# A change to a kernel

A Trainium2 kernel in Tile for eight cores. Each change is traced through the code before it is run; then its result is given, and at the end why.

## The inputs

From the reference program:

~~~python
kernel_name = 'mk_sandwich_d2_jaxref_r4_734202'
~~~

The reference program's inputs, by name, type and shape, before any split over the cores:

~~~text
L0_attn_x: bfloat16 [4, 1024, 256]
L0_attn_Wq: bfloat16 [256, 256]
L0_attn_Wk: bfloat16 [256, 256]
L0_attn_Wv: bfloat16 [256, 256]
L0_ffn_theta: bfloat16 [256, 256]
L0_ffn_phi: bfloat16 [256, 256]
L0_ffn_theta_noise: bfloat16 [256, 256]
L0_ffn_phi_noise: bfloat16 [256, 256]
L1_attn_w_qkv: bfloat16 [3, 16, 16, 256]
L1_attn_w_o: bfloat16 [256, 256]
L1_ffn_w1_w: bfloat16 [1024, 256]
L1_ffn_w1_s: bfloat16 [1024]
L1_ffn_w2_w: bfloat16 [1024, 256]
L1_ffn_w2_s: bfloat16 [1024]
L1_ffn_h1_w: bfloat16 [1024, 1024]
L1_ffn_h1_s: bfloat16 [1024]
L1_ffn_h2_w: bfloat16 [1024, 1024]
L1_ffn_h2_s: bfloat16 [1024]
L1_ffn_w3_w: bfloat16 [256, 1024]
L1_ffn_w3_s: bfloat16 [256]
~~~

## The kernel

This version passes the check below.

~~~python
import math
import ml_dtypes
import numpy as np
import concourse.bass as bass
import concourse.tile as tile
from concourse import mybir
BF = mybir.dt.bfloat16
F32 = mybir.dt.float32
ACT = mybir.ActivationFunctionType
ALU = mybir.AluOpType
AX = mybir.AxisListType
GROUPS = [list(range(8))]
EPS = 1e-5
ALL8 = ("core_a", "core_b", "hbm")
def input_shard_spec():
    return {
        "L0_attn_x": (("core_a", "core_b"), None, None),
        "L1_ffn_w1_w": (ALL8, None),
        "L1_ffn_w2_w": (ALL8, None),
        "L1_ffn_h1_w": (ALL8, None),
        "L1_ffn_h2_w": (ALL8, None),
        "L1_ffn_w3_w": (None, ALL8),
    }
def const_table():
    t = np.zeros((2, 128, 192), np.float32)
    i = np.arange(128)
    q = np.arange(64)
    for j in range(2):
        ok = (i[None, :] <= i[:, None]) if j == 1 else (i[None, :] < i[:, None])
        t[j, :, 0:128] = np.where(ok, 0.0, -1e30)
        t[j, 0:64, 128:192] = q[:, None] <= q[None, :]
        t[j, 64:128, 128:192] = (q[:, None] <= q[None, :]) if j == 1 else (q[:, None] < q[None, :])
    return t.astype(ml_dtypes.bfloat16)
def static_table():
    t = np.zeros((128, 264), np.float32)
    i = np.arange(128)
    t[:, 0:128] = np.eye(128)
    t[:, 128:256] = np.where(i[None, :] <= i[:, None], 0.0, -1e30)
    t[:, 256:264] = i[:, None] // 16 == np.arange(8)[None, :]
    return t.astype(ml_dtypes.bfloat16)
def kernel(tc, ins, outs):
    nc = tc.nc
    out = outs[0]
    V, S, P, G, D = nc.vector, nc.scalar, nc.tensor, nc.gpsimd, nc.sync
    with (
        tc.sbuf_pool(name="cst", bufs=1) as cst,
        tc.sbuf_pool(name="wk", bufs=2) as wk,
        tc.psum_pool(name="ps", bufs=1) as ps,
    ):
        def psA(shape, dt=F32, name="pa"):
            return ps.tile(shape, dt, name=name, tag="pa", bufs=2)
        def psS(shape, dt=F32, name="pS"):
            return ps.tile(shape, dt, name=name, tag="pS", bufs=2)
        def copy(eng, out, in_):
            (eng.copy if eng is S else eng.tensor_copy)(out=out, in_=in_)
        jd = D.partition_id() % 2
        pid_v = V.partition_id()
        jv = pid_v % 2
        jp = P.partition_id() % 2
        ctab = nc.inline_tensor(const_table(), name="ctab")
        stab = nc.inline_tensor(static_table(), name="stab")
        xb = cst.tile([128, 4, 2, 256], BF, name="xb")
        x_src = ins["L0_attn_x"][0].rearrange("(w p two) d -> p w two d", p=128, two=2)
        CS = cst.tile([128, 264], BF, name="CS")
        for w in range(2):
            D.dma_start(out=xb[:, 2 * w:2 * w + 2], in_=x_src[:, 2 * w:2 * w + 2])
            if w == 0:
                D.dma_start(out=CS[:], in_=stab[:])
        ang = [cst.tile([128, 2, 512], BF, name=f"ang{n}") for n in range(2)]
        D.dma_start(out=ang[1][:, 0], in_=ins["L0_ffn_phi"].rearrange("(b p) d -> p b d", p=128))
        D.dma_start(out=ang[1][:, 1], in_=ins["L0_ffn_phi_noise"].rearrange("(b p) d -> p b d", p=128))
        C = cst.tile([128, 192], BF, name="C")
        D.dma_start(out=C[:], in_=ctab[bass.ds(jd, 1)].rearrange("o p c -> (o p) c"))
        ident = CS[:, 0:128]
        mbias = [CS[:, 128:256], C[:, 0:128]]
        hmask = CS[:, 256:264]
        mask01 = C[:, 128:192]
        def load(nm, src, shape, eng, dt=BF):
            t = cst.tile(shape, dt, name=nm)
            eng.dma_start(out=t[:], in_=src)
            return t
        e0 = cst.tile([128, 4096], BF, name="e0", tag="hs1")
        e1 = cst.tile([128, 4096], BF, name="e1", tag="hs0")
        wqk_n = e1[:, 0:1024].rearrange("p (n b d) -> p n b d", n=2, b=2)
        S.dma_start(out=wqk_n[:, 0], in_=ins["L0_attn_Wq"].rearrange("(b p) d -> p b d", p=128))
        S.dma_start(out=wqk_n[:, 1], in_=ins["L0_attn_Wk"].rearrange("(b p) d -> p b d", p=128))
        S.dma_start(out=ang[0][:, 0], in_=ins["L0_ffn_theta"].rearrange("(b p) d -> p b d", p=128))
        S.dma_start(out=ang[0][:, 1], in_=ins["L0_ffn_theta_noise"].rearrange("(b p) d -> p b d", p=128))
        wv_n = load("wv_n", ins["L0_attn_Wv"].rearrange("(b p) d -> p b d", p=128), [128, 2, 256], S)
        wqkv_n = e1[:, 2048:3584].rearrange("p (b m) -> p b m", b=6)
        D.dma_start(out=wqkv_n, in_=ins["L1_attn_w_qkv"].rearrange("q h k m -> (q h k) m").rearrange("(b p) m -> p b m", p=128))
        wo_n = load("wo_n", ins["L1_attn_w_o"].rearrange("(b p) d -> p b d", p=128), [128, 2, 256], D)
        w12_n = cst.tile([128, 2, 256], BF, name="w12_n")
        D.dma_start(out=w12_n[:, 0], in_=ins["L1_ffn_w1_w"][:])
        D.dma_start(out=w12_n[:, 1], in_=ins["L1_ffn_w2_w"][:])
        h_n = cst.tile([128, 2, 1024], BF, name="h_n")
        D.dma_start(out=h_n[:, 0], in_=ins["L1_ffn_h1_w"][:])
        D.dma_start(out=h_n[:, 1], in_=ins["L1_ffn_h2_w"][:])
        w3_n = load("w3_n", ins["L1_ffn_w3_w"].rearrange("(b p) i -> p b i", p=128), [128, 2, 128], D)
        scal = cst.tile([128, 4, 8], F32, name="scal")
        for n, k in enumerate(["w1_s", "w2_s", "h1_s", "h2_s"]):
            G.dma_start(out=scal[:, n], in_=ins["L1_ffn_" + k].rearrange("(b p) -> p b", p=128))
        s3 = cst.tile([128, 2], F32, name="s3")
        G.dma_start(out=s3[:], in_=ins["L1_ffn_w3_s"].rearrange("(b p) -> p b", p=128))
        epsb = cst.tile([128, 1], F32, name="epsb")
        V.memset(epsb[:], EPS)
        csT = cst.tile([128, 2, 512], BF, name="csT")
        MAGIC = 12582912.0
        bia = cst.tile([128, 2], F32, name="bia")
        G.memset(bia[:, 0:1], 0.25)
        G.memset(bia[:, 1:2], MAGIC)
        S.preload_act_table_set("silu_and_others")
        turn = []
        for n in range(2):
            a = wk.tile([128, 512], F32, name="ang_a", tag="f2k", bufs=4)
            u = wk.tile([128, 512], F32, name="ang_u", tag="f2k", bufs=4)
            G.tensor_tensor(out=a[:], in0=ang[n][:, 0], in1=ang[n][:, 1], op=ALU.add)
            S.activation(out=a[:], in_=a[:], func=ACT.Identity, scale=1.0 / (2 * math.pi), bias=bia[:, 0:1] if n == 0 else 0.0)
            S.activation(out=u[:], in_=a[:], func=ACT.Identity, bias=bia[:, 1:2])
            turn.append((a, u))
        def trig():
            for n, (a, u) in enumerate(turn):
                V.scalar_tensor_tensor(out=a[:], in0=u[:], scalar=-MAGIC, in1=a[:], op0=ALU.add, op1=ALU.subtract)
                if n == 0:
                    S.activation(out=u[:], in_=a[:], func=ACT.Sin, scale=-6.283185)
                    G.tensor_scalar(out=csT[:, :, 0:256], in0=u[:].rearrange("p (b o) -> p b o", b=2), scalar1=-1.0, scalar2=None, op0=ALU.add)
                else:
                    sin1 = S.activation(out=csT[:, :, 256:512], in_=a[:].rearrange("p (b o) -> p b o", b=2), func=ACT.Sin, scale=-6.283185)
            return sin1
        def mean_var(src, mv):
            st = wk.tile([128, 6], F32, name="st", tag="st", bufs=8)
            V.bn_stats(out=st[:], in_=src)
            V.bn_aggr(out=mv, in_=st[:])
        def rstd_of(var, n, eps=True):
            r = wk.tile([128, n], F32, name="rstd", tag="rstd", bufs=8)
            S.activation(out=r[:], in_=var, func=ACT.Ln, bias=epsb[:] if eps else 0.0)
            S.activation(out=r[:], in_=r[:], func=ACT.Exp, scale=-0.5)
            return r
        def rstd_newton(var, n, nm):
            v = cst.tile([128, n], F32, name="nv" + nm)
            y = cst.tile([128, n], F32, name="ny" + nm)
            t = cst.tile([128, n], F32, name="nt" + nm)
            V.tensor_scalar(out=v[:], in0=var, scalar1=EPS, scalar2=None, op0=ALU.add)
            V.tensor_scalar(out=t[:].bitcast(mybir.dt.int32), in0=v[:].bitcast(mybir.dt.int32), scalar1=1, scalar2=None, op0=ALU.arith_shift_right)
            V.tensor_scalar(out=y[:].bitcast(mybir.dt.int32), in0=t[:].bitcast(mybir.dt.int32), scalar1=-1, scalar2=0x5F3759DF, op0=ALU.mult, op1=ALU.add)
            for _ in range(2):
                V.scalar_tensor_tensor(out=t[:], in0=y[:], scalar=-0.5, in1=y[:], op0=ALU.mult, op1=ALU.mult)
                V.tensor_tensor(out=t[:], in0=t[:], in1=v[:], op=ALU.mult)
                V.scalar_tensor_tensor(out=y[:], in0=t[:], scalar=1.5, in1=y[:], op0=ALU.add, op1=ALU.mult)
            return y
        def transpose_group(blocks, dst, eng):
            pt = psA([128, len(blocks), 128], BF, name="wtp")
            for i, b in enumerate(blocks):
                P.transpose(out=pt[:, i], in_=b, identity=ident)
            copy(eng, dst, pt[:])
        wqkT = e1[:, 1024:2048].rearrange("p (n b d) -> p n b d", n=2, b=2)
        for n in range(2):
            transpose_group([wqk_n[:, n, ib, 128 * db:128 * (db + 1)] for db in range(2) for ib in range(2)],
                            wqkT[:, n].rearrange("p a (b q) -> p (a b) q", b=2), S)
        A = cst.tile([128, 2, 256], BF, name="A")
        for ib in range(2):
            pA = psA([128, 256])
            for db in range(2):
                P.matmul(out=pA[:], lhsT=wqkT[:, 0, db, 128 * ib:128 * (ib + 1)], rhs=wqkT[:, 1, db], start=db == 0, stop=db == 1)
            S.mul(out=A[:, ib], in_=pA[:], mul=1.0 / 16)
        xn = e0[:, 0:2048].rearrange("p (w s d) -> p w s d", s=2, w=4)
        xnT = e0[:, 2048:4096].rearrange("p (k s q) -> p k s q", k=2, s=2)
        for hf in range(2):
            mv0 = cst.tile([128, 4, 2], F32, name=f"mv0{hf}")
            for i in range(4):
                mean_var(xb[:, 2 * hf + i // 2, i % 2], mv0[:, i])
            r0 = rstd_newton(mv0[:, :, 1], 4, str(hf))
            for i in range(4):
                V.tensor_scalar(out=xn[:, 2 * hf + i // 2, i % 2], in0=xb[:, 2 * hf + i // 2, i % 2],
                                scalar1=mv0[:, i, 0:1], scalar2=r0[:, i:i + 1], op0=ALU.subtract, op1=ALU.mult)
            for s in range(2):
                transpose_group([xn[:, 2 * hf + w, s, 128 * k:128 * (k + 1)] for k in range(2) for w in range(2)],
                                xnT[:, :, s, 256 * hf:256 * hf + 256].rearrange("p k (w q) -> p k w q", w=2).rearrange("p k w q -> p k w q"), S)
        sin1 = trig()
        GT = cst.tile([128, 2, 512], BF, name="GT")
        for hf in range(2):
            for jb in range(2):
                pG = psA([128, 256], name="pG")
                for ib in range(2):
                    P.matmul(out=pG[:], lhsT=A[:, ib, 128 * jb:128 * (jb + 1)],
                             rhs=xnT[:, ib, bass.ds(jp, 1), 256 * hf:256 * (hf + 1)].rearrange("p o q -> p (o q)"), start=ib == 0, stop=ib == 1)
                copy(S if jb else V, GT[:, jb, 256 * hf:256 * (hf + 1)], pG[:])
        def centre(dst, src, eng, nm):
            for b in range(2):
                mv = cst.tile([128, 2], F32, name=f"cm_{nm}{b}")
                mean_var(src[b], mv[:])
                eng.tensor_scalar(out=dst[b], in0=src[b], scalar1=mv[:, 0:1], scalar2=None, op0=ALU.subtract)
        wv = cst.tile([128, 2, 256], BF, name="wv")
        centre([wv[:, b] for b in range(2)], [wv_n[:, b] for b in range(2)], G, "wv")
        def post_ln(src, res, dst, var_extra=None):
            mv = wk.tile([128, 2], F32, name="mv", tag="mv", bufs=8)
            mean_var(src, mv[:])
            if var_extra is not None:
                V.tensor_tensor(out=mv[:, 1:2], in0=mv[:, 1:2], in1=var_extra, op=ALU.add)
            r = rstd_of(mv[:, 1:2], 1, eps=var_extra is None)
            V.scalar_tensor_tensor(out=dst, in0=src, scalar=r[:], in1=res, op0=ALU.mult, op1=ALU.add)
        def pre_norm_T(x, dst, eng):
            mv = wk.tile([128, 2], F32, name="mvp", tag="mv", bufs=8)
            mean_var(x, mv[:])
            r = rstd_of(mv[:, 1:2], 1)
            xnb = wk.tile([128, 256], BF, name="xnb", tag="xnb", bufs=3)
            V.tensor_scalar(out=xnb[:], in0=x, scalar1=mv[:, 0:1], scalar2=r[:], op0=ALU.subtract, op1=ALU.mult)
            transpose_group([xnb[:, 128 * k:128 * (k + 1)] for k in range(2)], dst, eng)
        x2 = [cst.tile([128, 256], F32, name=f"x2_{t}") for t in range(4)]
        x2kv = [cst.tile([128, 2, 2, 2, 64], BF, name=f"x2kv{t}") for t in range(4)]
        xs = [cst.tile([128, 2, 128], BF, name=f"xs{t}") for t in range(4)]
        xall = [cst.tile([128, 8, 256], BF, name=f"xall{t}") for t in range(4)]
        with tc.issue_after(sin1.ins):
            S.preload_act_table_set("natural_log_exp_and_others")
        def layer0(t):
            nk = 128 * (t + 1)
            sp = psS([128, 2, 512])
            for s in range(2):
                for k in range(2):
                    P.matmul(out=sp[:, s, 0:nk], lhsT=GT[:, k, 128 * t:128 * (t + 1)], rhs=xnT[:, k, s, 0:nk], start=k == 0, stop=k == 1)
                    if k == 0:
                        P.matmul(out=sp[:, s, nk - 128:nk], lhsT=ident, rhs=mbias[s], start=False, stop=False, skip_group_check=True)
            nm = wk.tile([128, 1], F32, name="nm", bufs=4)
            V.tensor_reduce(out=nm[:], in_=sp[:, :, 0:nk], axis=AX.XY, op=ALU.max, negate=True)
            yield
            pr = wk.tile([128, 2, 512], BF, name="pr")
            sm = wk.tile([128, 1], F32, name="sm", bufs=4)
            with tc.issue_after(sin1.ins):
                S.activation(out=pr[:, :, 0:nk], in_=sp[:, :, 0:nk], func=ACT.Exp, bias=nm[:], accum_out=sm[:])
            yield
            prT = wk.tile([128, 2, 4, 128], BF, name="prT")
            for s in range(2):
                transpose_group([pr[:, s, 128 * w:128 * (w + 1)] for w in range(t + 1)], prT[:, s, 0:t + 1], V if s else S)
            yield
            U = wk.tile([128, 2, 128], BF, name="U")
            pu = psA([128, 2, 128], name="pu")
            for db in range(2):
                for s in range(2):
                    for w in range(t + 1):
                        P.matmul(out=pu[:, db], lhsT=xn[:, w, s, 128 * db:128 * (db + 1)], rhs=prT[:, s, w],
                                 start=(s == 0 and w == 0), stop=(s == 1 and w == t))
            copy(S, U[:], pu[:])
            yield
            py = ps.tile([128, 256], F32, name="py", tag="acc", bufs=2)
            for db in range(2):
                P.matmul(out=py[:], lhsT=U[:, db], rhs=wv[:, db], start=db == 0, stop=db == 1)
            se = wk.tile([128, 1], F32, name="se", bufs=4)
            V.tensor_scalar(out=se[:], in0=sm[:], scalar1=sm[:], scalar2=EPS, op0=ALU.mult, op1=ALU.mult)
            x1 = wk.tile([128, 256], F32, name="x1", bufs=4)
            post_ln(py[:], xb[:, t, bass.ds(jv, 1)].rearrange("p o d -> p (o d)"), x1[:], var_extra=se[:])
            yield
            x1T = wk.tile([128, 2, 128], BF, name="x1T", bufs=2)
            pre_norm_T(x1[:], x1T[:], S)
            yield
            pf = psS([128, 512], name="pf")
            for k in range(2):
                P.matmul(out=pf[:], lhsT=x1T[:, k], rhs=csT[:, k], start=k == 0, stop=k == 1)
            sq = wk.tile([128, 512], F32, name="sq", tag="f2k", bufs=4)
            S.activation(out=sq[:], in_=pf[:], func=ACT.Square)
            z = wk.tile([128, 256], F32, name="z")
            V.scalar_tensor_tensor(out=z[:], in0=sq[:, 0:256], scalar=2.0 ** -60, in1=sq[:, 256:512], op0=ALU.max, op1=ALU.add)
            S.activation(out=z[:], in_=z[:], func=ACT.Ln)
            S.activation(out=z[:], in_=z[:], func=ACT.Exp, scale=0.5)
            yield
            mv = wk.tile([128, 2], F32, name="mvz", tag="mv", bufs=8)
            mean_var(z[:], mv[:])
            r = rstd_of(mv[:, 1:2], 1)
            x2s = wk.tile([128, 256], F32, name="x2s", bufs=3)
            V.scalar_tensor_tensor(out=x2s[:], in0=z[:], scalar=r[:], in1=x1[:], op0=ALU.mult, op1=ALU.add)
            sh = wk.tile([128, 1], F32, name="sh", bufs=4)
            G.tensor_tensor(out=sh[:], in0=mv[:, 0:1], in1=r[:], op=ALU.mult)
            G.tensor_scalar(out=x2[t][:], in0=x2s[:], scalar1=sh[:], scalar2=None, op0=ALU.subtract)
            yield
            pre_norm_T(x2s[:], xs[t][:], S)
            with tc.collective(replica_groups=GROUPS, shared_outs=[xall[t][:]], sems=1, stream=f"xc{t}") as cc:
                inc = cc.remote_dma_broadcast_einops(
                    xall[t][:], xs[t][:].rearrange("p k q -> p (k q)"), remote_sem=cc.sems[0], repeat="R p f -> S p R f")
                cc.wait_inc(cc.sems[0], inc, acquire=[xall[t][:]])
            V.tensor_copy(out=x2kv[t][:, :, :, 0], in_=xs[t][:].rearrange("p k (b q) -> p k b q", b=2))
            yield
            V.tensor_copy(out=x2kv[t][:, :, :, 1],
                          in_=xall[t][:].rearrange("p (a j) f -> p a j f", j=2)[:, bass.ds(pid_v // 2, 1), bass.ds(1 - jv, 1)].rearrange("p a j (k b q) -> p (a j k) b q", k=2, b=2))
            yield
        def staggered(gens):
            n = 0
            live = dict(enumerate(gens))
            while live:
                for t in list(live):
                    if t <= n:
                        try:
                            next(live[t])
                        except StopIteration:
                            del live[t]
                n += 1
        staggered([layer0(t) for t in range(4)])
        wqkvT = cst.tile([128, 2, 768], BF, name="wqkvT")
        woT = cst.tile([128, 2, 256], BF, name="woT")
        wo_c = cst.tile([128, 2, 256], BF, name="wo_c")
        send = cst.tile([128, 22, 128], BF, name="send")
        wall = cst.tile([128, 8, 22, 128], BF, name="wall")
        for k in range(2):
            transpose_group([wqkv_n[:, b, 128 * k:128 * (k + 1)] for b in range(6)],
                            wqkvT[:, k].rearrange("p (b q) -> p b q", b=6), V)
            transpose_group([wo_n[:, b, 128 * k:128 * (k + 1)] for b in range(2)],
                            wo_c[:, k].rearrange("p (b q) -> p b q", b=2), V)
        centre([woT[:, b] for b in range(2)], [wo_c[:, b] for b in range(2)], G, "wo")
        w3_s = cst.tile([128, 2, 128], BF, name="w3_s")
        for b in range(2):
            G.tensor_scalar(out=w3_s[:, b], in0=w3_n[:, b], scalar1=s3[:, b:b + 1], scalar2=None, op0=ALU.mult)
        transpose_group([w12_n[:, n, 128 * k:128 * (k + 1)] for n in range(2) for k in range(2)], send[:, 0:4], V)
        transpose_group([h_n[:, 0, 128 * k:128 * (k + 1)] for k in range(8)], send[:, 4:12], V)
        transpose_group([h_n[:, 1, 128 * k:128 * (k + 1)] for k in range(8)], send[:, 12:20], V)
        w3_c = cst.tile([128, 2, 128], BF, name="w3_c")
        transpose_group([w3_s[:, b] for b in range(2)], w3_c[:], V)
        mv3 = cst.tile([128, 2], F32, name="mv3")
        mean_var(w3_c[:].rearrange("p b q -> p (b q)"), mv3[:])
        G.tensor_scalar(out=send[:, 20:22], in0=w3_c[:], scalar1=mv3[:, 0:1], scalar2=None, op0=ALU.subtract)
        with tc.collective(replica_groups=GROUPS, shared_outs=[wall[:]], sems=1, stream="wc") as cc:
            inc = cc.remote_dma_broadcast_einops(
                wall[:].rearrange("p r b q -> p r (b q)"), send[:].rearrange("p b q -> p (b q)"), remote_sem=cc.sems[0], repeat="R p f -> S p R f")
            cc.wait_inc(cc.sems[0], inc, acquire=[wall[:]])
        hm = cst.tile([128, 8, 128], BF, name="hm")
        G.tensor_copy(out=hm[:], in_=hmask.unsqueeze(2).to_broadcast([128, 8, 128]))
        peh = [cst.tile([128, 8, 128], BF, name=f"peh{n}") for n in range(2)]
        for n in range(2):
            G.memset(peh[n][:], 0.0)
        kT = [cst.tile([128, 2, 2, 128], BF, name=f"kT{t}") for t in range(4)]
        va = [cst.tile([128, 2, 16, 17], BF, name=f"va{t}") for t in range(4)]
        for t in range(4):
            G.memset(va[t][:], 1.0)
        x3 = [cst.tile([128, 256], F32, name=f"x3_{t}") for t in range(4)]
        x3T = cst.tile([128, 2, 512], BF, name="x3T")
        qms = {}
        def qkv(t):
            pq = psA([128, 2, 128], name="pq")
            for T in range(2):
                for k in range(2):
                    P.matmul(out=pq[:, T], lhsT=wqkvT[:, k, 128 * T:128 * (T + 1)], rhs=xs[t][:, k], start=k == 0, stop=k == 1)
            qs = wk.tile([128, 2, 128], BF, name="qs")
            V.tensor_scalar(out=qs[:], in0=pq[:], scalar1=0.25, scalar2=None, op0=ALU.mult)
            qms[t] = qm = wk.tile([128, 2, 8, 128], BF, name="qm")
            for T in range(2):
                V.tensor_tensor(out=qm[:, T], in0=hm[:], in1=qs[:, T].unsqueeze(1).to_broadcast([128, 8, 128]), op=ALU.mult)
            pk = psA([128, 2, 256], name="pk")
            for T in range(2):
                for k in range(2):
                    P.matmul(out=pk[:, T], lhsT=wqkvT[:, k, 256 + 128 * T:256 + 128 * (T + 1)],
                             rhs=x2kv[t][:, k].rearrange("p b s q -> p (b s q)"), start=k == 0, stop=k == 1)
            copy(V, kT[t][:].rearrange("p T b q -> p T (b q)"), pk[:])
            pv = psA([128, 2, 256], name="pv")
            for b in range(2):
                for k in range(2):
                    P.matmul(out=pv[:, b], lhsT=x2kv[t][:, k, b].rearrange("p s q -> p (s q)"), rhs=wqkvT[:, k, 512:768], start=k == 0, stop=k == 1)
            copy(V, va[t][:, :, :, 0:16], pv[:].rearrange("p b (h c) -> p b h c", c=16))
        def attend(t, acc, hooks):
            qm = qms[t]
            units = [(kb, T) for kb in range(2 * t + 2) for T in range(2)]
            pend = []
            def scores(kb, T):
                half = kb == 2 * t + 1
                q0 = 64 if half else 0
                sp = psS([128, 8, 128], name="sp")
                for g in range(2):
                    P.matmul(out=sp[:, 4 * g:4 * g + 4, q0:128], lhsT=kT[kb // 2][:, T, kb % 2],
                             rhs=qm[:, T, 4 * g:4 * g + 4, q0:128], start=True, stop=True)
                pe = peh[T] if half else wk.tile([128, 8, 128], BF, name="pe", bufs=4)
                S.activation(out=pe[:, :, q0:128], in_=sp[:, :, q0:128], func=ACT.Exp)
                if kb >= 2 * t:
                    V.tensor_tensor(out=pe[:, :, q0:q0 + 64], in0=pe[:, :, q0:q0 + 64],
                                    in1=mask01.unsqueeze(1).to_broadcast([128, 8, 64]), op=ALU.mult)
                return pe
            def values(kb, T, pe):
                for h in range(8):
                    P.matmul(out=acc[:, 8 * T + h], lhsT=pe[:, h], rhs=va[kb // 2][:, kb % 2, 8 * T + h],
                             start=kb == 0 and T == 0 and h == 0, stop=kb == 2 * t + 1, skip_group_check=True)
            for n, (kb, T) in enumerate(units):
                pend.append((kb, T, scores(kb, T)))
                if len(pend) > 1:
                    values(*pend.pop(0))
                if n in hooks:
                    hooks[n]()
            values(*pend.pop(0))
        def finish_a(t, acc):
            rc = wk.tile([128, 16], F32, name="rc")
            V.reciprocal(out=rc[:], in_=acc[:, :, 16])
            at = wk.tile([128, 16, 16], BF, name="at")
            V.tensor_tensor(out=at[:], in0=acc[:, :, 0:16], in1=rc[:].unsqueeze(2).to_broadcast([128, 16, 16]), op=ALU.mult)
            return at[:].rearrange("p h c -> p (h c)")
        def finish_b(t, atf):
            aT = wk.tile([128, 2, 128], BF, name="aT")
            transpose_group([atf[:, 128 * k:128 * (k + 1)] for k in range(2)], aT[:], V)
            po = psA([128, 256], name="po")
            for k in range(2):
                P.matmul(out=po[:], lhsT=aT[:, k], rhs=woT[:, k], start=k == 0, stop=k == 1)
            post_ln(po[:], x2[t][:], x3[t][:])
        def finish_c(t):
            pre_norm_T(x3[t][:], x3T[:, :, 128 * t:128 * (t + 1)], V)
        qkv(0)
        qkv(1)
        prev = None
        for t in range(4):
            acc = ps.tile([128, 16, 17], F32, name="acc", tag="acc", bufs=2)
            hooks = {}
            if t:
                hooks[0] = lambda t=t, a=prev: finish_b(t - 1, a)
                hooks[2] = lambda t=t: finish_c(t - 1)
                if t < 3:
                    hooks[3] = lambda t=t: qkv(t + 1)
            attend(t, acc, hooks)
            prev = finish_a(t, acc)
        finish_b(3, prev)
        finish_c(3)
        hs = [cst.tile([128, 8, 512], BF, name=f"h{n}", tag=f"hs{n % 2}") for n in range(3)]
        for r in range(8):
            pp = psS([128, 2, 512], name="p12")
            for n in range(2):
                for k in range(2):
                    P.matmul(out=pp[:, n], lhsT=wall[:, r, 2 * n + k], rhs=x3T[:, k], start=k == 0, stop=k == 1)
            a = wk.tile([128, 512], F32, name="silu", tag="f2k", bufs=4)
            S.activation(out=a[:], in_=pp[:, 0], func=ACT.Silu, scale=scal[:, 0, r:r + 1])
            V.scalar_tensor_tensor(out=hs[0][:, r], in0=pp[:, 1], scalar=scal[:, 1, r:r + 1], in1=a[:], op0=ALU.mult, op1=ALU.mult)
        for n in range(2):
            for r in range(8):
                p1 = psA([128, 512], name="ph")
                for k in range(8):
                    P.matmul(out=p1[:], lhsT=wall[:, r, 4 + 8 * n + k], rhs=hs[n][:, k], start=k == 0, stop=k == 7)
                last = S.activation(out=hs[n + 1][:, r], in_=p1[:], func=ACT.Gelu, scale=scal[:, 2 + n, r:r + 1])
        gat = [cst.tile([128, 8, 256], BF, name=f"gat{t}") for t in range(4)]
        with tc.issue_after(last.ins):
            S.preload_act_table_set("natural_log_exp_and_others")
        for t in range(4):
            pf = psA([128, 256], name="pf3")
            for k in range(8):
                P.matmul(out=pf[:], lhsT=hs[2][:, k, 128 * t:128 * (t + 1)], rhs=wall[:, k, 20:22].rearrange("p b q -> p (b q)"), start=k == 0, stop=k == 7)
            o = wk.tile([128, 256], BF, name="o", bufs=4)
            post_ln(pf[:], x3[t][:], o[:])
            with tc.collective(replica_groups=GROUPS, shared_outs=[gat[t][:]], sems=1, stream=f"gc{t}") as cc:
                inc = cc.remote_dma_broadcast_einops(gat[t][:], o[:], remote_sem=cc.sems[0], repeat="R p f -> S p R f")
                cc.wait_inc(cc.sems[0], inc, acquire=[gat[t][:]])
            dst = out.rearrange("b (w p two) d -> w p b two d", p=128, two=2)[t]
            (D if t % 2 == 0 else S).dma_start(out=dst.rearrange("p b two d -> p (b two) d") if False else dst, in_=gat[t][:].rearrange("p (b two) d -> p b two d", two=2))
~~~

## The check

Each version is built for the chip and then run in the instruction-level simulator with its race detector on. The run must end, and the outputs must be finite and agree with the reference within bounds. A version can fail by a data race, a semaphore race, a deadlock, NaN or inf, wrong values, a read of memory that it has not written, or a refusal by the build. The simulator fills memory that was never written with NaN and refuses most reads of bytes that still belong to an earlier tile. Tile gives a tile its slot at its first write; tiles of one tag take their slots in the order in which the code first writes them, while other ready work may be reordered; a deadlock over slots is found when the kernel is built. The race detector takes semaphore waits and drains, with what follows from them, as order. Queue order serves between TensorE's matmuls and transposes, except in the row-tile case below; on another engine it does not order a compute instruction's write after an earlier compute instruction's read, whatever the distance. It also counts as data races, when nothing orders them, two engines on one PSUM bank and 32-partition quadrant, reads included; two matmuls from different row tiles of one tiling mode into one bank and quadrant; and two Pool instructions in which different Q7 cores both read or both write the same 16 partitions, the cores being counted from each operand's start partition. A wait on an engine's compute instruction covers its earlier compute instructions. Most reads of SBUF or PSUM bytes last written under another tensor's name are refused, padding included.

## Change 1, to the kernel above

~~~diff
--- before.py
+++ after.py
@@ -48,7 +48,7 @@
         tc.psum_pool(name="ps", bufs=1) as ps,
     ):
         def psA(shape, dt=F32, name="pa"):
-            return ps.tile(shape, dt, name=name, tag="pa", bufs=2)
+            return ps.tile(shape, dt, name=name, tag="pa", bufs=3)
         def psS(shape, dt=F32, name="pS"):
             return ps.tile(shape, dt, name=name, tag="pS", bufs=2)
         def copy(eng, out, in_):
@@ -57,6 +57,7 @@
         pid_v = V.partition_id()
         jv = pid_v % 2
         jp = P.partition_id() % 2
+        jg = G.partition_id() % 2
         ctab = nc.inline_tensor(const_table(), name="ctab")
         stab = nc.inline_tensor(static_table(), name="stab")
         xb = cst.tile([128, 4, 2, 256], BF, name="xb")
@@ -97,11 +98,6 @@
         D.dma_start(out=h_n[:, 0], in_=ins["L1_ffn_h1_w"][:])
         D.dma_start(out=h_n[:, 1], in_=ins["L1_ffn_h2_w"][:])
         w3_n = load("w3_n", ins["L1_ffn_w3_w"].rearrange("(b p) i -> p b i", p=128), [128, 2, 128], D)
-        scal = cst.tile([128, 4, 8], F32, name="scal")
-        for n, k in enumerate(["w1_s", "w2_s", "h1_s", "h2_s"]):
-            G.dma_start(out=scal[:, n], in_=ins["L1_ffn_" + k].rearrange("(b p) -> p b", p=128))
-        s3 = cst.tile([128, 2], F32, name="s3")
-        G.dma_start(out=s3[:], in_=ins["L1_ffn_w3_s"].rearrange("(b p) -> p b", p=128))
         epsb = cst.tile([128, 1], F32, name="epsb")
         V.memset(epsb[:], EPS)
         csT = cst.tile([128, 2, 512], BF, name="csT")
@@ -114,10 +110,18 @@
         for n in range(2):
             a = wk.tile([128, 512], F32, name="ang_a", tag="f2k", bufs=4)
             u = wk.tile([128, 512], F32, name="ang_u", tag="f2k", bufs=4)
-            G.tensor_tensor(out=a[:], in0=ang[n][:, 0], in1=ang[n][:, 1], op=ALU.add)
+            add = G.tensor_tensor(out=a[:], in0=ang[n][:, 0], in1=ang[n][:, 1], op=ALU.add)
             S.activation(out=a[:], in_=a[:], func=ACT.Identity, scale=1.0 / (2 * math.pi), bias=bia[:, 0:1] if n == 0 else 0.0)
             S.activation(out=u[:], in_=a[:], func=ACT.Identity, bias=bia[:, 1:2])
             turn.append((a, u))
+        xo = cst.tile([128, 4, 256], BF, name="xo")
+        scal = cst.tile([128, 4, 8], F32, name="scal")
+        s3 = cst.tile([128, 2], F32, name="s3")
+        with tc.issue_after(add.ins):
+            G.tensor_copy(out=xo[:], in_=xb[:, :, bass.ds(jg, 1)].rearrange("p w o d -> p w (o d)"))
+            G.dma_start(out=s3[:], in_=ins["L1_ffn_w3_s"].rearrange("(b p) -> p b", p=128))
+            for n, k in enumerate(["w1_s", "w2_s", "h1_s", "h2_s"]):
+                G.dma_start(out=scal[:, n], in_=ins["L1_ffn_" + k].rearrange("(b p) -> p b", p=128))
         def trig():
             for n, (a, u) in enumerate(turn):
                 V.scalar_tensor_tensor(out=a[:], in0=u[:], scalar=-MAGIC, in1=a[:], op0=ALU.add, op1=ALU.subtract)
@@ -136,16 +140,16 @@
             S.activation(out=r[:], in_=var, func=ACT.Ln, bias=epsb[:] if eps else 0.0)
             S.activation(out=r[:], in_=r[:], func=ACT.Exp, scale=-0.5)
             return r
-        def rstd_newton(var, n, nm):
-            v = cst.tile([128, n], F32, name="nv" + nm)
-            y = cst.tile([128, n], F32, name="ny" + nm)
-            t = cst.tile([128, n], F32, name="nt" + nm)
-            V.tensor_scalar(out=v[:], in0=var, scalar1=EPS, scalar2=None, op0=ALU.add)
-            V.tensor_scalar(out=t[:].bitcast(mybir.dt.int32), in0=v[:].bitcast(mybir.dt.int32), scalar1=1, scalar2=None, op0=ALU.arith_shift_right)
+        def rstd_newton(var, n, eps=True):
+            v, y, t = (wk.tile([128, n], F32, name="nw" + c, tag="nw" + c, bufs=4) for c in "vyt")
+            if eps:
+                V.tensor_scalar(out=v[:], in0=var, scalar1=EPS, scalar2=None, op0=ALU.add)
+                var = v[:]
+            V.tensor_scalar(out=t[:].bitcast(mybir.dt.int32), in0=var.bitcast(mybir.dt.int32), scalar1=1, scalar2=None, op0=ALU.arith_shift_right)
             V.tensor_scalar(out=y[:].bitcast(mybir.dt.int32), in0=t[:].bitcast(mybir.dt.int32), scalar1=-1, scalar2=0x5F3759DF, op0=ALU.mult, op1=ALU.add)
             for _ in range(2):
                 V.scalar_tensor_tensor(out=t[:], in0=y[:], scalar=-0.5, in1=y[:], op0=ALU.mult, op1=ALU.mult)
-                V.tensor_tensor(out=t[:], in0=t[:], in1=v[:], op=ALU.mult)
+                V.tensor_tensor(out=t[:], in0=t[:], in1=var, op=ALU.mult)
                 V.scalar_tensor_tensor(out=y[:], in0=t[:], scalar=1.5, in1=y[:], op0=ALU.add, op1=ALU.mult)
             return y
         def transpose_group(blocks, dst, eng):
@@ -169,7 +173,7 @@
             mv0 = cst.tile([128, 4, 2], F32, name=f"mv0{hf}")
             for i in range(4):
                 mean_var(xb[:, 2 * hf + i // 2, i % 2], mv0[:, i])
-            r0 = rstd_newton(mv0[:, :, 1], 4, str(hf))
+            r0 = rstd_newton(mv0[:, :, 1], 4)
             for i in range(4):
                 V.tensor_scalar(out=xn[:, 2 * hf + i // 2, i % 2], in0=xb[:, 2 * hf + i // 2, i % 2],
                                 scalar1=mv0[:, i, 0:1], scalar2=r0[:, i:i + 1], op0=ALU.subtract, op1=ALU.mult)
@@ -192,17 +196,17 @@
                 eng.tensor_scalar(out=dst[b], in0=src[b], scalar1=mv[:, 0:1], scalar2=None, op0=ALU.subtract)
         wv = cst.tile([128, 2, 256], BF, name="wv")
         centre([wv[:, b] for b in range(2)], [wv_n[:, b] for b in range(2)], G, "wv")
-        def post_ln(src, res, dst, var_extra=None):
+        def post_ln(src, res, dst, var_extra=None, rstd=rstd_of):
             mv = wk.tile([128, 2], F32, name="mv", tag="mv", bufs=8)
             mean_var(src, mv[:])
             if var_extra is not None:
                 V.tensor_tensor(out=mv[:, 1:2], in0=mv[:, 1:2], in1=var_extra, op=ALU.add)
-            r = rstd_of(mv[:, 1:2], 1, eps=var_extra is None)
+            r = rstd(mv[:, 1:2], 1, eps=var_extra is None)
             V.scalar_tensor_tensor(out=dst, in0=src, scalar=r[:], in1=res, op0=ALU.mult, op1=ALU.add)
-        def pre_norm_T(x, dst, eng):
+        def pre_norm_T(x, dst, eng, rstd=rstd_of):
             mv = wk.tile([128, 2], F32, name="mvp", tag="mv", bufs=8)
             mean_var(x, mv[:])
-            r = rstd_of(mv[:, 1:2], 1)
+            r = rstd(mv[:, 1:2], 1)
             xnb = wk.tile([128, 256], BF, name="xnb", tag="xnb", bufs=3)
             V.tensor_scalar(out=xnb[:], in0=x, scalar1=mv[:, 0:1], scalar2=r[:], op0=ALU.subtract, op1=ALU.mult)
             transpose_group([xnb[:, 128 * k:128 * (k + 1)] for k in range(2)], dst, eng)
@@ -241,13 +245,13 @@
                                  start=(s == 0 and w == 0), stop=(s == 1 and w == t))
             copy(S, U[:], pu[:])
             yield
-            py = ps.tile([128, 256], F32, name="py", tag="acc", bufs=2)
+            py = ps.tile([128, 256], F32, name="py", tag="pa", bufs=3)
             for db in range(2):
                 P.matmul(out=py[:], lhsT=U[:, db], rhs=wv[:, db], start=db == 0, stop=db == 1)
             se = wk.tile([128, 1], F32, name="se", bufs=4)
             V.tensor_scalar(out=se[:], in0=sm[:], scalar1=sm[:], scalar2=EPS, op0=ALU.mult, op1=ALU.mult)
             x1 = wk.tile([128, 256], F32, name="x1", bufs=4)
-            post_ln(py[:], xb[:, t, bass.ds(jv, 1)].rearrange("p o d -> p (o d)"), x1[:], var_extra=se[:])
+            post_ln(py[:], xo[:, t], x1[:], var_extra=se[:])
             yield
             x1T = wk.tile([128, 2, 128], BF, name="x1T", bufs=2)
             pre_norm_T(x1[:], x1T[:], S)
@@ -281,7 +285,7 @@
             V.tensor_copy(out=x2kv[t][:, :, :, 1],
                           in_=xall[t][:].rearrange("p (a j) f -> p a j f", j=2)[:, bass.ds(pid_v // 2, 1), bass.ds(1 - jv, 1)].rearrange("p a j (k b q) -> p (a j k) b q", k=2, b=2))
             yield
-        def staggered(gens):
+        def staggered(gens, extra):
             n = 0
             live = dict(enumerate(gens))
             while live:
@@ -292,29 +296,40 @@
                         except StopIteration:
                             del live[t]
                 n += 1
-        staggered([layer0(t) for t in range(4)])
+                next(extra, None)
         wqkvT = cst.tile([128, 2, 768], BF, name="wqkvT")
         woT = cst.tile([128, 2, 256], BF, name="woT")
         wo_c = cst.tile([128, 2, 256], BF, name="wo_c")
         send = cst.tile([128, 22, 128], BF, name="send")
         wall = cst.tile([128, 8, 22, 128], BF, name="wall")
-        for k in range(2):
-            transpose_group([wqkv_n[:, b, 128 * k:128 * (k + 1)] for b in range(6)],
-                            wqkvT[:, k].rearrange("p (b q) -> p b q", b=6), V)
-            transpose_group([wo_n[:, b, 128 * k:128 * (k + 1)] for b in range(2)],
-                            wo_c[:, k].rearrange("p (b q) -> p b q", b=2), V)
-        centre([woT[:, b] for b in range(2)], [wo_c[:, b] for b in range(2)], G, "wo")
         w3_s = cst.tile([128, 2, 128], BF, name="w3_s")
-        for b in range(2):
-            G.tensor_scalar(out=w3_s[:, b], in0=w3_n[:, b], scalar1=s3[:, b:b + 1], scalar2=None, op0=ALU.mult)
-        transpose_group([w12_n[:, n, 128 * k:128 * (k + 1)] for n in range(2) for k in range(2)], send[:, 0:4], V)
-        transpose_group([h_n[:, 0, 128 * k:128 * (k + 1)] for k in range(8)], send[:, 4:12], V)
-        transpose_group([h_n[:, 1, 128 * k:128 * (k + 1)] for k in range(8)], send[:, 12:20], V)
         w3_c = cst.tile([128, 2, 128], BF, name="w3_c")
-        transpose_group([w3_s[:, b] for b in range(2)], w3_c[:], V)
-        mv3 = cst.tile([128, 2], F32, name="mv3")
-        mean_var(w3_c[:].rearrange("p b q -> p (b q)"), mv3[:])
-        G.tensor_scalar(out=send[:, 20:22], in0=w3_c[:], scalar1=mv3[:, 0:1], scalar2=None, op0=ALU.subtract)
+        def wtp(blocks, dst, eng):
+            pt = ps.tile([128, len(blocks), 128], BF, name="wtp2", tag="acc", bufs=1)
+            for i, b in enumerate(blocks):
+                P.transpose(out=pt[:, i], in_=b, identity=ident)
+            copy(eng, dst, pt[:])
+        def weights():
+            for k in range(2):
+                wtp([wqkv_n[:, b, 128 * k:128 * (k + 1)] for b in range(6)], wqkvT[:, k].rearrange("p (b q) -> p b q", b=6), S if k else V)
+                yield
+            wtp([wo_n[:, b, 128 * k:128 * (k + 1)] for k in range(2) for b in range(2)],
+                wo_c[:].rearrange("p k (b q) -> p (k b) q", b=2), S)
+            centre([woT[:, b] for b in range(2)], [wo_c[:, b] for b in range(2)], G, "wo")
+            yield
+            wtp([w12_n[:, n, 128 * k:128 * (k + 1)] for n in range(2) for k in range(2)], send[:, 0:4], V)
+            yield
+            for n in range(2):
+                wtp([h_n[:, n, 128 * k:128 * (k + 1)] for k in range(8)], send[:, 4 + 8 * n:12 + 8 * n], V if n else S)
+                yield
+            for b in range(2):
+                G.tensor_scalar(out=w3_s[:, b], in0=w3_n[:, b], scalar1=s3[:, b:b + 1], scalar2=None, op0=ALU.mult)
+            wtp([w3_s[:, b] for b in range(2)], w3_c[:], S)
+            mv3 = cst.tile([128, 2], F32, name="mv3")
+            mean_var(w3_c[:].rearrange("p b q -> p (b q)"), mv3[:])
+            G.tensor_scalar(out=send[:, 20:22], in0=w3_c[:], scalar1=mv3[:, 0:1], scalar2=None, op0=ALU.subtract)
+            yield
+        staggered([layer0(t) for t in range(4)], weights())
         with tc.collective(replica_groups=GROUPS, shared_outs=[wall[:]], sems=1, stream="wc") as cc:
             inc = cc.remote_dma_broadcast_einops(
                 wall[:].rearrange("p r b q -> p r (b q)"), send[:].rearrange("p b q -> p (b q)"), remote_sem=cc.sems[0], repeat="R p f -> S p R f")
@@ -329,8 +344,9 @@
         for t in range(4):
             G.memset(va[t][:], 1.0)
         x3 = [cst.tile([128, 256], F32, name=f"x3_{t}") for t in range(4)]
-        x3T = cst.tile([128, 2, 512], BF, name="x3T")
+        x3T = [cst.tile([128, 2, 128], BF, name=f"x3T{t}") for t in range(4)]
         qms = {}
+        last_exp = [None]
         def qkv(t):
             pq = psA([128, 2, 128], name="pq")
             for T in range(2):
@@ -364,7 +380,7 @@
                     P.matmul(out=sp[:, 4 * g:4 * g + 4, q0:128], lhsT=kT[kb // 2][:, T, kb % 2],
                              rhs=qm[:, T, 4 * g:4 * g + 4, q0:128], start=True, stop=True)
                 pe = peh[T] if half else wk.tile([128, 8, 128], BF, name="pe", bufs=4)
-                S.activation(out=pe[:, :, q0:128], in_=sp[:, :, q0:128], func=ACT.Exp)
+                last_exp[0] = S.activation(out=pe[:, :, q0:128], in_=sp[:, :, q0:128], func=ACT.Exp)
                 if kb >= 2 * t:
                     V.tensor_tensor(out=pe[:, :, q0:q0 + 64], in0=pe[:, :, q0:q0 + 64],
                                     in1=mask01.unsqueeze(1).to_broadcast([128, 8, 64]), op=ALU.mult)
@@ -386,20 +402,20 @@
             at = wk.tile([128, 16, 16], BF, name="at")
             V.tensor_tensor(out=at[:], in0=acc[:, :, 0:16], in1=rc[:].unsqueeze(2).to_broadcast([128, 16, 16]), op=ALU.mult)
             return at[:].rearrange("p h c -> p (h c)")
-        def finish_b(t, atf):
+        def finish_b(t, atf, rstd=rstd_of):
             aT = wk.tile([128, 2, 128], BF, name="aT")
             transpose_group([atf[:, 128 * k:128 * (k + 1)] for k in range(2)], aT[:], V)
             po = psA([128, 256], name="po")
             for k in range(2):
                 P.matmul(out=po[:], lhsT=aT[:, k], rhs=woT[:, k], start=k == 0, stop=k == 1)
-            post_ln(po[:], x2[t][:], x3[t][:])
-        def finish_c(t):
-            pre_norm_T(x3[t][:], x3T[:, :, 128 * t:128 * (t + 1)], V)
+            post_ln(po[:], x2[t][:], x3[t][:], rstd=rstd)
+        def finish_c(t, rstd=rstd_of):
+            pre_norm_T(x3[t][:], x3T[t][:], V, rstd=rstd)
         qkv(0)
         qkv(1)
         prev = None
         for t in range(4):
-            acc = ps.tile([128, 16, 17], F32, name="acc", tag="acc", bufs=2)
+            acc = ps.tile([128, 16, 17], F32, name="acc", tag="acc", bufs=1)
             hooks = {}
             if t:
                 hooks[0] = lambda t=t, a=prev: finish_b(t - 1, a)
@@ -408,34 +424,53 @@
                     hooks[3] = lambda t=t: qkv(t + 1)
             attend(t, acc, hooks)
             prev = finish_a(t, acc)
-        finish_b(3, prev)
-        finish_c(3)
+        with tc.issue_after(last_exp[0].ins):
+            S.preload_act_table_set("silu_and_others")
         hs = [cst.tile([128, 8, 512], BF, name=f"h{n}", tag=f"hs{n % 2}") for n in range(3)]
+        def gate(r, t0, t1):
+            pp = psS([128, 2, 512], name="p12")
+            c0, c1 = 128 * t0, 128 * t1
+            for n in range(2):
+                for t in range(t0, t1):
+                    for k in range(2):
+                        P.matmul(out=pp[:, n, 128 * t:128 * t + 128], lhsT=wall[:, r, 2 * n + k], rhs=x3T[t][:, k], start=k == 0, stop=k == 1)
+            a = wk.tile([128, 512], F32, name="silu", tag="f2k", bufs=4)
+            S.activation(out=a[:, c0:c1], in_=pp[:, 0, c0:c1], func=ACT.Silu, scale=scal[:, 0, r:r + 1])
+            V.scalar_tensor_tensor(out=hs[0][:, r, c0:c1], in0=pp[:, 1, c0:c1], scalar=scal[:, 1, r:r + 1], in1=a[:, c0:c1], op0=ALU.mult, op1=ALU.mult)
         for r in range(8):
-            pp = psS([128, 2, 512], name="p12")
-            for n in range(2):
-                for k in range(2):
-                    P.matmul(out=pp[:, n], lhsT=wall[:, r, 2 * n + k], rhs=x3T[:, k], start=k == 0, stop=k == 1)
-            a = wk.tile([128, 512], F32, name="silu", tag="f2k", bufs=4)
-            S.activation(out=a[:], in_=pp[:, 0], func=ACT.Silu, scale=scal[:, 0, r:r + 1])
-            V.scalar_tensor_tensor(out=hs[0][:, r], in0=pp[:, 1], scalar=scal[:, 1, r:r + 1], in1=a[:], op0=ALU.mult, op1=ALU.mult)
-        for n in range(2):
-            for r in range(8):
-                p1 = psA([128, 512], name="ph")
-                for k in range(8):
-                    P.matmul(out=p1[:], lhsT=wall[:, r, 4 + 8 * n + k], rhs=hs[n][:, k], start=k == 0, stop=k == 7)
-                last = S.activation(out=hs[n + 1][:, r], in_=p1[:], func=ACT.Gelu, scale=scal[:, 2 + n, r:r + 1])
+            gate(r, 0, 3)
+            if r == 0:
+                finish_b(3, prev, rstd=rstd_newton)
+                finish_c(3, rstd=rstd_newton)
+        for r in range(8):
+            gate(r, 3, 4)
+        def hidden(n, r, c0, c1):
+            p1 = psA([128, 512], name="ph")
+            for k in range(8):
+                P.matmul(out=p1[:, c0:c1], lhsT=wall[:, r, 4 + 8 * n + k], rhs=hs[n][:, k, c0:c1], start=k == 0, stop=k == 7)
+            return S.activation(out=hs[n + 1][:, r, c0:c1], in_=p1[:, c0:c1], func=ACT.Gelu, scale=scal[:, 2 + n, r:r + 1])
         gat = [cst.tile([128, 8, 256], BF, name=f"gat{t}") for t in range(4)]
-        with tc.issue_after(last.ins):
-            S.preload_act_table_set("natural_log_exp_and_others")
-        for t in range(4):
-            pf = psA([128, 256], name="pf3")
+        def last(t, rstd):
+            pf = ps.tile([128, 256], F32, name="pf3", tag="acc", bufs=1)
             for k in range(8):
                 P.matmul(out=pf[:], lhsT=hs[2][:, k, 128 * t:128 * (t + 1)], rhs=wall[:, k, 20:22].rearrange("p b q -> p (b q)"), start=k == 0, stop=k == 7)
             o = wk.tile([128, 256], BF, name="o", bufs=4)
-            post_ln(pf[:], x3[t][:], o[:])
+            post_ln(pf[:], x3[t][:], o[:], rstd=rstd)
             with tc.collective(replica_groups=GROUPS, shared_outs=[gat[t][:]], sems=1, stream=f"gc{t}") as cc:
                 inc = cc.remote_dma_broadcast_einops(gat[t][:], o[:], remote_sem=cc.sems[0], repeat="R p f -> S p R f")
                 cc.wait_inc(cc.sems[0], inc, acquire=[gat[t][:]])
             dst = out.rearrange("b (w p two) d -> w p b two d", p=128, two=2)[t]
-            (D if t % 2 == 0 else S).dma_start(out=dst.rearrange("p b two d -> p (b two) d") if False else dst, in_=gat[t][:].rearrange("p (b two) d -> p b two d", two=2))
+            (D if t % 2 == 0 else S).dma_start(out=dst, in_=gat[t][:].rearrange("p (b two) d -> p b two d", two=2))
+        for r in range(8):
+            hidden(0, r, 0, 512)
+        todo = []
+        for t0, t1 in ((0, 2), (2, 3), (3, 4)):
+            for r in range(8):
+                g = hidden(1, r, 128 * t0, 128 * t1)
+                if r == 0:
+                    for t in todo:
+                        last(t, rstd_newton)
+            todo = range(t0, t1)
+        with tc.issue_after(g.ins):
+            S.preload_act_table_set("natural_log_exp_and_others")
+        last(3, rstd_of)
~~~

### Trace

1. The diff, hunk by hunk.
 - `psA` goes from `bufs=2` to `bufs=3` on PSUM tag `pa`.
 - `jg = G.partition_id() % 2` is a new Pool register value.
 - The `scal` and `s3` loads move behind `add`. A new SBUF tile `xo` [128, 4, 256] BF is filled by a Pool copy from `xb`.
 - `rstd_newton` takes its three tiles from `wk` (tags `nwv`, `nwy`, `nwt`, `bufs=4`) instead of six `cst` tiles.
 - `post_ln` and `pre_norm_T` gain an `rstd` argument.
 - `py` moves from tag `acc` to `pa`, and its residual is read from `xo`.
 - `weights()` becomes a generator stepped by `staggered`, and its transposes use `wtp2` on tag `acc`, `bufs=1`.
 - `x3T` becomes four tiles of [128, 2, 128].
 - `acc` drops to `bufs=1`.
 - `gate`, `hidden` and `last` work on column ranges, a `silu_and_others` preload is added after attention's last exp, and the last `natural_log_exp_and_others` preload moves.

2. PSUM banks. `pa` holds at most 2 KiB: [8, 128] BF no longer uses it, but `pk` [2, 256] F32 is 2048 bytes. That gives 3 banks. `pS` is [2, 512] F32, two banks in each of two slots, giving 4. `acc` is one bank, since `wtp2` with eight blocks is 8·128·2 = 2048 bytes and `acc` is 1088. The sum is 8 of 8, so PSUM fits exactly.

3. Can the single `acc` slot deadlock? Each `wtp2` is freed by its own `copy`. Attention's `acc` is freed by `finish_a(t, acc)`, which the code places before the next `attend`. `pf3` is freed inside `post_ln`. No release needs a later `acc` tile, so no cycle closes.

4. Can `py` block `pa`? It is released by the `scalar_tensor_tensor` of `post_ln`, in the same segment, and that needs `sm`, `se`, `xo` and `r` but no other `pa` tile. No cycle here either.

5. Does `weights()` finish? Its yields number 2 + 1 + 1 + 2 + 1 = 7. A `layer0` has 10 yields, hence 11 calls of `next`; t=3 starts at n=3 and ends at n=13. That is 14 trips, so `next(extra, None)` runs all seven parts before the `wc` collective reads `send`. The merged `wo` transpose lists k outside b, matching `"p k (b q) -> p (k b) q"`.

6. Who writes `xo` before `post_ln` reads it? The line `G.tensor_copy(out=xo[:], in_=xb[:, :, bass.ds(jg, 1)]...)` covers all four windows under that name. Source and destination are SBUF, legal for Pool, and both views have shape [128, 4, 256]. `s3` and `scal` are still loaded before use in code order.

7. Accumulation in `gate`. For r=0 the loop writes `pp[:, 0, 0:128]` with k=0 and k=1, then 128:256, then 256:384. Each `start` clears the flags of the whole bank, but the earlier group is already complete. The Trainium skill's PSUM page says that only bits are cleared, not data. Columns 384:512 are neither written nor read on this trip; `gate(r, 3, 4)` writes and reads exactly that range in a fresh tile.

8. Column ranges in the tail. Trips are (0,2), (2,3), (3,4). At the second trip's r=0, `last(0)` and `last(1)` read columns 0:256 of `hs[2]`, written for all r on the first trip. `last(2)` follows on the third, and `last(3, rstd_of)` at the end. `hs[2]` takes tag `hs0` from `hs[0]`, whose last readers are the `hidden(0, r, 0, 512)` calls, issued earlier.

9. Newton values. All calls have `eps=True`, because none passes `var_extra` with `rstd_newton`. `v` is therefore always written before the bitcast read. The arithmetic is unchanged.

10. SBUF growth is `xo` at 2048 bytes, plus 3·4·32 = 384 for the `wk` Newton tags, less 6·32 = 192. That is +2240; four `x3T` tiles equal the old one. Is there room? The large users make a byte sum necessary, padding tiles to 32 bytes.

11. `cst` before the change, running total.
 - `xb` 4096, `CS` 544, `ang` 4096, `C` 384, `hs0`+`hs1` 16384: 25504.
 - `wv_n`, `wo_n`, `w12_n` 3072, `h_n` 4096, `w3_n` 512: 33184.
 - `scal`, `s3`, `epsb` 192, `csT` 2048, `bia` 32, Newton 192, `A` 1024, `mv0` 64, `GT` 2048, `wv` 1024, `cm_wv` 64: 39872.
 - `x2` 4096, `x2kv` 4096, `xs` 2048, `xall` 16384: 66496.
 - `wqkvT` 3072, `woT`+`wo_c` 2048, `cm_wo` 64, `send` 5632, `wall` 45056: 122368.
 - `w3_s`, `w3_c`, `mv3` 1056, `hm` 2048, `peh` 4096, `kT` 4096, `va` 4352, `x3` 4096, `x3T` 2048, `gat` 16384: 160544.

12. `wk` before: `f2k` 8192, `st`+`rstd`+`mv` 768, `xnb` 1536, `pr` 4096, `prT` 4096, `U` 1024, `x1` 4096, `x1T` 1024, `z` 2048, `x2s` 3072, `nm`+`sm`+`se`+`sh` 512, `qs` 1024, `qm` 8192, `pe` 8192, `rc` 128, `at` 1024, `aT` 1024, `o` 2048. The sum is 52096.

13. Before the change the total is 160544 + 52096 = 212640. The Trainium skill's SBUF page gives 224 KiB active less 16 KiB of descriptor scratch, about 208 KiB, or 212992 bytes. The passing code fits with 352 bytes left, which agrees with it building. After the change the total is 212640 + 2240 = 214880, which is 1888 bytes over. Could padding account for the excess? The pads of the small tiles come to roughly 1.3 KiB, so the unpadded total is over as well.

14. Both pools stay open for the whole kernel, and each tag keeps its slots; `xo` has its own tag in `cst` and shares with nothing. `xb` also keeps its space.

15. Weighing: slots, banks, accumulation, coverage and column ranges all close. The one fault found is space: `xo` costs 2048 bytes where about 352 remain. It would be met at allocation, before any instruction runs. The page's "about 208 KiB" leaves some doubt on the exact limit. The forecast is a refusal by the build for lack of SBUF.

Verdict before the run: the build refuses it (chance of passing: 24 in 100).

### Result

The version was refused by the build.

~~~text
ValueError: Not enough space for pool "wk" with 51.25 kb per partition, max_allocated=0 in MemoryType.SB. There was 49.25 kb per partition left
Pool allocated at kernel.py:59
~~~

## Trying a fix

Steps 13 and 15 found this: pool "wk" needs 51.25 kb, step 12's 52096 plus 384 bytes, but 49.25 kb is left, so 2 kb is missing. `xo` can take dead `ang[0]`'s slot; `GT` in `ang[1]`'s adds margin, since 2 kb alone only reaches equality.

~~~diff
--- before.py
+++ after.py
@@ -68,5 +68,5 @@
             if w == 0:
                 D.dma_start(out=CS[:], in_=stab[:])
-        ang = [cst.tile([128, 2, 512], BF, name=f"ang{n}") for n in range(2)]
+        ang = [cst.tile([128, 2, 512], BF, name=f"ang{n}", tag=f"ag{n}") for n in range(2)]
         D.dma_start(out=ang[1][:, 0], in_=ins["L0_ffn_phi"].rearrange("(b p) d -> p b d", p=128))
         D.dma_start(out=ang[1][:, 1], in_=ins["L0_ffn_phi_noise"].rearrange("(b p) d -> p b d", p=128))
@@ -115,5 +115,5 @@
             S.activation(out=u[:], in_=a[:], func=ACT.Identity, bias=bia[:, 1:2])
             turn.append((a, u))
-        xo = cst.tile([128, 4, 256], BF, name="xo")
+        xo = cst.tile([128, 4, 256], BF, name="xo", tag="ag0")
         scal = cst.tile([128, 4, 8], F32, name="scal")
         s3 = cst.tile([128, 2], F32, name="s3")
@@ -182,5 +182,5 @@
                                 xnT[:, :, s, 256 * hf:256 * hf + 256].rearrange("p k (w q) -> p k w q", w=2).rearrange("p k w q -> p k w q"), S)
         sin1 = trig()
-        GT = cst.tile([128, 2, 512], BF, name="GT")
+        GT = cst.tile([128, 2, 512], BF, name="GT", tag="ag1")
         for hf in range(2):
             for jb in range(2):
~~~

All four tiles are 2048 bytes, so two shared slots save 4096 and leave about 2 kb spare. The last readers of `ang` are the two Pool adds, which precede the first writes of `xo` and `GT` in the code and need neither, so no slot cycle closes. `xo` and `GT` are written in full before use. The remaining risk is a second fault in the reordered tail or the single `acc` slot, hidden until now by the refusal. Chance of passing: 82 in 100.

The patched version passed the check.

The pass confirms that 4096 bytes recovered are enough; the patched version was not run on a chip. The patch cures the fault and keeps the whole change. It gives up little: the first write of `xo` now waits for the first Pool add, and that of `GT` for the second. Whether the `xo` hunk alone suffices was not run. Another place to mend would be `hm`, also 2048 bytes and written later, in `ang[1]`'s slot; that was not run either.

## Why change 1 failed

A pool must fit in what the open pools before it leave in each partition; the build's message states it. In `cst` each tag keeps its own slot for the whole kernel, even after its last read, so `ang` still cost 4096 bytes when `xo` was added.

Before the change nothing but a small margin protected these lines: the room now left, plus the 2048 bytes of `xo`, less the 192 of the six Newton tiles, exceeded step 12's sum by about 192 bytes.

On a chip. The build refuses this version, so no program exists and nothing reaches a chip.

The trace in hindsight. The verdict was right and for the right cause. Steps 10 to 12 decided it, and their sums for `cst` and `wk` hold.

Step 13 is false in "352 bytes left" (about 192, by the message and the recounted `cst`) and "1888 bytes over" (2048). Step 15 repeats "about 352 remain". Both took the approximate 208 KiB of the Trainium skill's SBUF page as 212992 bytes; the message and the recounted `cst` of 162400 imply 212832, 160 less.

The refusal settled step 15's doubt about the exact limit, but no instruction that steps 2 to 9 trace was run. The patched version keeps the lines that those steps trace, apart from the tag of `xo`, and its pass shows no second fault there.

To carry over. When a change adds or enlarges an SBUF tile or raises a `bufs`, sum every tag of the pools open at once in padded bytes, each times its `bufs`. Treat the skill's approximate limit as an upper bound when only a few hundred bytes were free. To find room, look in the same pool for a tile whose last use comes before the new tile's first write and does not depend on it; the shared slot takes the larger size, so the smaller of the two is what is saved.
